# A change to a kernel

A Trainium2 kernel in Tile. Each change is traced through the code before it is run; then its result is given, and at the end why.

## The inputs

From the reference program:

~~~python
kernel_name = 'mk_decoder_preln_d4_seqx_r8_42da43'
~~~

The reference program's inputs, by name, type and shape:

~~~text
x: float32 [128, 64, 128]
ctx_1024: float32 [128, 64, 128]
mask_Bx1xSxS2_bf0: bool [128, 1, 64, 64]
L0_attn_Wq: float32 [128, 128]
L0_attn_Wk: float32 [128, 128]
L0_attn_Wv: float32 [128, 128]
L0_attn_Wo: float32 [128, 128]
L0_attn_bo: float32 [128]
L0_attn_Aq: float32 [16, 128]
L0_attn_Bq: float32 [128, 16]
L0_attn_Ak: float32 [16, 128]
L0_attn_Bk: float32 [128, 16]
L0_attn_Av: float32 [16, 128]
L0_attn_Bv: float32 [128, 16]
L0_attn_Ao: float32 [16, 128]
L0_attn_Bo: float32 [128, 16]
L0_xattn_w_q: float32 [128, 128]
L0_xattn_b_q: float32 [128]
L0_xattn_w_k: float32 [128, 128]
L0_xattn_b_k: float32 [128]
L0_xattn_w_v: float32 [128, 128]
L0_xattn_b_v: float32 [128]
L0_xattn_w_o: float32 [128, 128]
L0_xattn_b_o: float32 [128]
L0_ffn_gate_weight: float32 [64, 128]
L0_ffn_e_bias: float32 [64]
L0_ffn_w1: float32 [64, 64, 128]
L0_ffn_w2: float32 [64, 128, 64]
L0_ffn_w3: float32 [64, 64, 128]
L0_ffn_shared_gate: float32 [128, 128]
L0_ffn_shared_up: float32 [128, 128]
L0_ffn_shared_down: float32 [128, 128]
L1_attn_qkv_w: float32 [384, 128]
L1_attn_qkv_b: float32 [384]
L1_attn_proj_w: float32 [128, 128]
L1_attn_proj_b: float32 [128]
L1_attn_rel_pos_emb: float32 [255, 128]
L1_xattn_Wq: float32 [128, 128]
L1_xattn_bq: float32 [128]
L1_xattn_Wk: float32 [128, 128]
L1_xattn_bk: float32 [128]
L1_xattn_Wv: float32 [128, 128]
L1_xattn_bv: float32 [128]
L1_xattn_gamma: float32 [128]
L1_xattn_beta: float32 [128]
L1_ffn_w_gate: float32 [512, 128]
L1_ffn_w_up: float32 [512, 128]
L1_ffn_w_down: float32 [128, 512]
L2_attn_wq: float32 [128, 128]
L2_attn_wk: float32 [32, 128]
L2_attn_wv: float32 [32, 128]
L2_attn_wo: float32 [128, 128]
L2_xattn_wq: float32 [128, 128]
L2_xattn_wk: float32 [128, 128]
L2_xattn_wv: float32 [128, 128]
L2_xattn_wo: float32 [128, 128]
L2_xattn_bo: float32 [128]
L2_ffn_gate_w: float32 [16, 128]
L2_ffn_up_w: float32 [16, 512, 128]
L2_ffn_up_b: float32 [16, 512]
L2_ffn_gw: float32 [16, 512, 128]
L2_ffn_gb: float32 [16, 512]
L2_ffn_down_w: float32 [16, 128, 512]
L2_ffn_down_b: float32 [16, 128]
L2_ffn_sh_gate_w: float32 [256, 128]
L2_ffn_sh_up_w: float32 [256, 128]
L2_ffn_sh_down_w: float32 [128, 256]
L3_attn_Wq: float32 [128, 128]
L3_attn_bq: float32 [128]
L3_attn_Wk: float32 [8, 128]
L3_attn_Wv: float32 [8, 128]
L3_attn_bv: float32 [8]
L3_attn_Wo: float32 [128, 128]
L3_attn_bo: float32 [128]
L3_xattn_wq_w: float32 [128, 128]
L3_xattn_wq_b: float32 [128]
L3_xattn_wk_w: float32 [128, 128]
L3_xattn_wk_b: float32 [128]
L3_xattn_wv_w: float32 [128, 128]
L3_xattn_wv_b: float32 [128]
L3_xattn_wo_w: float32 [128, 128]
L3_xattn_wo_b: float32 [128]
L3_xattn_ln_g: float32 [128]
L3_xattn_ln_b: float32 [128]
L3_ffn_Wq: float32 [128, 128]
L3_ffn_Wk: float32 [128, 128]
L3_ffn_Wv: float32 [128, 128]
L3_ffn_Wo: float32 [128, 128]
L3_ffn_g1: float32 [128]
L3_ffn_b1: float32 [128]
L3_ffn_g2: float32 [128]
L3_ffn_b2: float32 [128]
L3_ffn_Wg: float32 [128, 8]
L3_ffn_W1: float32 [8, 128, 64]
L3_ffn_W2: float32 [8, 64, 128]
~~~

## The kernel

This version passes the check below. Parts that the changes do not touch are left out, as marked.

~~~python
from contextlib import ExitStack
import numpy as np
import concourse.bass as bass
import concourse.tile as tile
from concourse import mybir
F32 = mybir.dt.float32
BF16 = mybir.dt.bfloat16
I32 = mybir.dt.int32
U32 = mybir.dt.uint32
U8 = mybir.dt.uint8
AF = mybir.ActivationFunctionType
ALU = mybir.AluOpType
# ... lines 13 to 15 left out
P = 128
# ... lines 17 to 19 left out
G = 4
# ... lines 21 to 24 left out
RSQRT8 = float(np.float32(1.0) / np.float32(np.sqrt(8.0)))
# ... lines 26 to 47 left out
class Decoder:
    def __init__(self, ctx, tc, t, out, nt):
        self.tc, self.nc, self.t, self.out = tc, tc.nc, t, out
        self.nt, self.ng = nt, nt // G
# ... lines 52 to 63 left out
        self.causal = consts[:, 256:320]
# ... lines 65 to 89 left out
        nc.vector.tensor_copy(self.causalh, self.causal)
# ... lines 91 to 122 left out
    def three(self, rows, pool, name):
        nc = self.nc
        k, n = rows.shape
        with self.tc.tile_pool(name=f"{name}_t", bufs=1) as tp:
# ... lines 127 to 161 left out
    def norm_act(self, dst, src, stats):
# ... lines 163 to 167 left out
        for i in range(G):
            nc.scalar.activation(
                dst[:, i, :], src[:, i, :], AF.Identity, bias=nb[:, i : i + 1],
                scale=rs[:, i : i + 1],
            )
    def norm(self, dst, src, stats=None):
# ... lines 174 to 179 left out
    def turned(self, src, pool, tag, scale=None, bias=None, name="xT"):
# ... lines 181 to 185 left out
        if scale is None and bias is None:
            nc.scalar.copy(dst, ps)
        else:
            nc.scalar.activation(
                dst, ps, AF.Identity, bias=0.0 if bias is None else bias,
                scale=1.0 if scale is None else scale,
            )
        return dst
    def chain(self, name, subs, hooks=None, before=None, late=None, spare=None):
        nc, tc = self.nc, self.tc
        with ExitStack() as c:
            pool = lambda *a, **k: c.enter_context(tc.tile_pool(*a, **k))
            table = lambda: nc.scalar.preload_act_table_set("natural_log_exp_and_others")
            if before is None:
                tc.keep_in_program_order(table())
            c.enter_context(tc.manual_schedule())
            wp = pool(name=f"{name}_w", bufs=1)
            makers, subs = subs, []
            def setup():
                subs.extend(make(wp) for make in makers)
            if before is not None:
                before(setup)
                table()
            else:
                with tc.tile_pool(name=f"{name}_pw", bufs=2, space=PSUM) as self.pS:
                    setup()
            self.kept = 6 if name == "l1" else 5
            self.gp = pool(name=f"{name}_g", bufs=2)
            self.pS = pool(name=f"{name}_ps", bufs=4, space=PSUM)
            self.pT = pool(name=f"{name}_pt", bufs=1, space=PSUM)
            self.pO = pool(name=f"{name}_po", bufs=2, space=PSUM)
            ng = self.ng * len(subs)
            groups = [
                dict(subs[i // self.ng], n=i, g=i % self.ng) for i in range(ng)
            ]
            at = lambda i: groups[i] if 0 <= i < ng else None
            do = lambda f, i: f(groups[i]) if 0 <= i < ng else None
            unit = lambda u: at(u // 2)
            nu = 2 * ng
            for i, q in enumerate(groups[-self.ng :]):
                own = late if late and i >= self.ng - 2 else hooks
                q["hooks"] = {**q.get("hooks", {}), **(own or {})}
            tables, self.tables = self.tables, []
            far = max([k[1] for q in groups for k in q.get("hooks", {})] + [5])
            def feed(q):
                if q["n"] < self.ng:
                    q["fed"] = []
                    for i, table in enumerate(tables):
                        tag = ["am", "fed"][i]
                        add = self.gp.tile([P, 2 * G, S], F32, tag=tag, name=f"fed{i}")
                        add = add.rearrange("p (g a) k -> p g (a k)", g=G)
                        self.load_rows(add, table, q["g"], nc.scalar)
                        q["fed"].append(add)
            def fed(q):
                if q["n"] < self.ng:
                    xg = self.x[:, q["g"] * G : (q["g"] + 1) * G, :]
                    engine = nc.vector if q["n"] < 2 else nc.gpsimd
                    for add in q.pop("fed"):
                        engine.tensor_tensor(out=xg, in0=xg, in1=add, op=ALU.add)
            def once(f, i):
                if 0 <= i < ng and f.__name__ not in groups[i]:
                    groups[i][f.__name__] = True
                    f(groups[i])
            def hooked(half, u):
                for q in groups[max(0, (u - far) // 2) : u // 2 + 1]:
                    f = q.get("hooks", {}).get((half, u - 2 * q["n"]))
                    if f is not None:
                        f(q)
            for u in range(-10, max(nu + 6, nu + far - 1)):
                odd = u % 2
                e = u // 2
                now, then = unit(u), unit(u - 1)
                linear = now and now["kind"] == "linear"
                if odd:
                    if not linear:
                        once(self.normed, e + 3)
                else:
                    do(feed, e + 5)
                    do(fed, e + 4)
                    do(self.fetched, e + 3)
                    do(self.inner, e + 2)
                    if not linear:
                        once(self.measured, e + 3)
                hooked("a", u)
                if now:
                    self.weights(u, 0, now)
                if unit(u + 1):
                    self.maxima(u + 1, unit(u + 1))
                if then:
                    self.mix(u - 1, 1, then)
                    self.divide(u - 1, then)
                if now:
                    self.weights(u, 1, now)
                if odd:
                    do(self.finished, e - 1)
                    if linear:
                        once(self.normed, e + 3)
                    do(self.projected, e + 2)
                    do(self.biased, e + 2)
                else:
                    do(self.valued, e + 1)
                    do(self.turned_in, e + 2)
                    if linear:
                        once(self.measured, e + 3)
                hooked("b", u)
                if now:
# ... lines 292 to 298 stand in the diff
                        once(self.normed, e + 3)
                hooked("c", u)
                if spare is not None and u >= nu + 4:
                    spare(u - nu - 4)
    def place(self):
        return self.pS.tile([P, 512], F32, tag="ps", name="ps")
    def fetched(self, q):
        g = q["g"]
        if q["source"] == "ctx":
            q["srcT"] = self.gp.tile([P, W], F32, tag="cT", name="cT", bufs=3)
            self.nc.sync.dma_start(out=q["srcT"], in_=self.t["ctxT"][:, g * W : (g + 1) * W])
        if q["kind"] == "linear":
            q["um"] = self.gp.tile([P, 2 * G, S], U8, tag="um", name="um", bufs=3)
            for i in range(2):
                self.nc.sync.dma_start(
                    out=q["um"][i * S : (i + 1) * S],
                    in_=self.t["maskT"][:, g * 2 * G : (g + 1) * 2 * G, :],
                )
    def measured(self, q):
        g = q["g"]
        q["stats"] = self.stats(self.x[:, g * G : (g + 1) * G, :])
    def normed(self, q):
        g = q["g"]
        q["xn"] = self.gp.tile([P, G, P], F32, tag="xn", name="xn", bufs=self.kept)
        norm = self.norm_act if q.get("norm") == "act" else self.norm
        norm(q["xn"], self.x[:, g * G : (g + 1) * G, :], q["stats"])
        q["inner"] = q["xn"]
        if q.get("affine") is not None:
            q["stats"] = self.stats(q["xn"])
    def inner(self, q):
        if q.get("affine") is not None:
            q["inner"] = self.gp.tile([P, G, P], F32, tag="xi", name="xi", bufs=1)
            self.norm(q["inner"], q["xn"], q["stats"])
    def biased(self, q):
        if q.get("bo") is not None:
            g = q["g"]
            xg = self.x[:, g * G : (g + 1) * G, :]
            self.nc.gpsimd.tensor_tensor(out=xg, in0=xg, in1=bc(q["bo"], 1, G), op=ALU.add)
    def turned_in(self, q):
# ... lines 338 to 343 left out
        if q.get("affine") is not None:
            scale, bias = q["affine"]
            self.nc.scalar.activation(q["xT"], ps, AF.Identity, bias=bias, scale=scale)
# ... lines 347 to 350 left out
    def projected(self, q):
        nc = self.nc
        linear = q["kind"] == "linear"
        kx, qx = self.kx[q["n"] % 2], self.qx[q["n"] % 2]
        for k, src, bias, scale in (
            ("k", q["srcT"], q.get("bk"), 1.0),
            ("q", q["xT"], q.get("bq"), q["scale"] if q.get("mask") == "bias" else 1.0),
        ):
# ... lines 359 to 361 left out
            if bias is None:
                nc.scalar.activation(dst, ps, AF.Copy, scale=scale)
            else:
                nc.scalar.activation(dst, ps, AF.Identity, bias=bias, scale=scale)
            q[f"{k}T"] = dst
        q["kx"], q["qx"] = kx, qx
        if not linear:
# ... lines 369 to 375 left out
    def valued(self, q):
# ... lines 377 to 380 left out
        bv3 = q.get("bv3")
# ... lines 382 to 397 left out
        if q["kind"] == "guarded":
# ... lines 399 to 409 left out
        if q["kind"] == "linear":
# ... lines 411 to 414 left out
    def maxima(self, u, q):
        if q["kind"] == "linear":
            return
        nc = self.nc
        mask = q.get("mask")
# ... lines 420 to 422 left out
        for r in range(4):
            f = slice((r % 2) * 64, (r % 2) * 64 + 64)
            if mask == "causal":
# ... lines 426 to 429 left out
        for i in range(2):
            for s in range(2):
                for r in range(4):
                    f = slice(r * 32, (r + 1) * 32)
                    k = slice(t0 + i * P + s * S, t0 + i * P + (s + 1) * S)
                    nc.tensor.matmul(
                        ps[r][s * S : (s + 1) * S, i * 256 : (i + 1) * 256],
                        lhsT=qT[f, k], rhs=kx[f, :, k],
                        start=mask != "causal", stop=mask != "causal" or i == 1,
                    )
        m = self.sm.tile([P, 2, 4, 4], F32, name="m")
        for r in range(4):
            if mask == "bias":
# ... lines 443 to 460 left out
    def turn_maxima(self, u, q):
        if q["kind"] == "linear":
# ... lines 463 to 471 left out
    def weights(self, u, i, q):
        nc = self.nc
        mask, scale = q.get("mask"), q["scale"]
# ... lines 475 to 477 left out
        softmax = q["kind"] != "linear"
        for a in range(2):
            f = slice(a * 64, (a + 1) * 64)
            if mask == "causal":
# ... lines 482 to 485 left out
        if mask == "bias":
# ... lines 487 to 498 left out
        for s in range(2):
            for o in range(2):
                for a in range(2):
                    f = slice(a * 64, (a + 1) * 64)
                    k = slice(t0 + s * S, t0 + (s + 1) * S)
                    nc.tensor.matmul(
# ... lines 505 to 508 left out
                        start=s == 0 and mask is None,
                        stop=s == 1 and not softmax,
                    )
        if softmax:
# ... lines 513 to 522 left out
        if not softmax:
# ... lines 524 to 529 left out
            nc.vector.scalar_tensor_tensor(
                out=pa, in0=s0[:, 0:4], scalar=scale, in1=am, op0=ALU.mult, op1=ALU.add,
            )
            nc.scalar.activation(pb, s0[:, 4:8], AF.Copy, scale=scale)
# ... lines 534 to 537 left out
        nc.scalar.activation(p, s0, AF.Exp, scale=1.0 if mask == "bias" else scale)
        if q["kind"] == "guarded":
            nc.vector.tensor_scalar_max(p, p, 0.0)
    def mix(self, u, i, q):
# ... lines 542 to 556 left out
        if q["kind"] == "linear":
# ... lines 558 to 565 left out
    def divide(self, u, q):
# ... lines 567 to 573 left out
        if q["kind"] == "linear":
# ... lines 575 to 577 left out
        nc.scalar.activation(r, den, AF.Ln, bias=self.tiny if q["kind"] == "guarded" else 0.0)
        nc.scalar.activation(r, r, AF.Exp, scale=-1.0)
# ... lines 580 to 587 left out
    def finished(self, q):
# ... lines 589 to 593 left out
        bo3 = q.get("bo3")
        py = self.place().rearrange("p (i d) -> p i d", d=P)
# ... lines 596 to 627 left out
    def l0_attn(self, wp):
# ... lines 629 to 635 left out
        nc.sync.dma_start(out=b, in_=self.t["lora_BT"])
        for i, k in enumerate("qkvo"):
            ps = self.place()[:, 0:P]
            nc.tensor.matmul(ps, lhsT=a[:, i, :], rhs=b[:, i, :], start=True, stop=True)
            nc.vector.scalar_tensor_tensor(
                out=w[k], in0=ps, scalar=1.0 / 16, in1=w[k], op0=ALU.mult, op1=ALU.add
            )
        for g in range(3, self.ng):
            self.load_x(g)
        self.rel = {}
        def load(q):
            for i, k in enumerate(("rel", "rel_r")):
                if q["g"] == 2 + 4 * i:
                    rel = wp.tile([H, 8, P], F32, tag="small", name=f"{k}_sb")
                    q["rel"] = rel.rearrange("h a (b d) -> h (a b) d", d=HD)[:, 0:127, :]
                    nc.gpsimd.dma_start(out=q["rel"], in_=self.t[k])
        def table(q):
            for i, k in enumerate(("rel", "rel_r")):
                if q["g"] == 2 + 4 * i:
                    q["tab"] = wp.tile([H, 127], F32, name=f"{k}_tab")
                    nc.vector.tensor_reduce(q["tab"], q["rel"], AX.X, ALU.add)
                    self.rel[k] = self.dram.tile([H, S * 127], F32, name=f"{k}_scratch")
        def spread(q):
            for i, k in enumerate(("rel", "rel_r")):
                if q["g"] == 2 + 4 * i:
                    nc.gpsimd.dma_start(
                        out=self.rel[k].rearrange("h (t u) -> h t u", u=127), in_=bc(q["tab"], 1, S)
                    )
        return dict(
            hooks={("c", 2): load, ("c", 4): table, ("c", 5): spread},
            w=w, source="self", finish=self.add_to_x, bo=self.output_bias("L0_attn_bo", wp), scale=RSQRT8,
            kind="softmax",
        )
    def l0_xattn(self, wp):
        w = self.qkvo(["L0_xattn_w_q", "L0_xattn_w_k", "L0_xattn_w_v", "L0_xattn_w_o"], wp)
        v = self.vec
# ... lines 672 to 678 stand in the diff
        w = self.qkvo(["L1_attn_WqT", "L1_attn_WkT", "L1_attn_WvT", "L1_attn_projT"], wp)
        v = self.vec
        self.biasm = wp.tile([P, H, S], F32, name="biasm")
        both = wp.tile([P, H, S], BF16, name="bias_hm")
        low = wp.tile([P, H, S], BF16, name="bias_l")
        self.bias_t = both, low
        with self.tc.tile_pool(name="l1_bias", bufs=1) as bp:
            self.l1_biases(bp)
        bqs = wp.tile([P, 1], F32, name="bqs")
        nc.vector.tensor_scalar_mul(bqs, v["L1_attn_bq"], RSQRT8)
# ... lines 689 to 695 stand in the diff
        both, low = self.bias_t
        bias_t = pool.tile([P, H, S], F32, name="bias_t")
        for k, dst, causal in (
            ("rel", self.biasm, self.causal), ("rel_r", bias_t, self.causal_t)
        ):
            scratch = self.rel[k]
            view = scratch[:, 63 : 63 + S * 126].rearrange("h (t v) -> t h v", v=126)[:, :, 0:S]
            for s in range(2):
                nc.sync.dma_start(out=dst[s * S : (s + 1) * S], in_=view)
            nc.vector.tensor_tensor(out=dst, in0=dst, in1=bc(causal, 1, H), op=ALU.add)
        top = pool.tile([P, H, S], BF16, name="bias_h")
        nc.vector.tensor_copy(top, bias_t)
        nc.vector.tensor_copy(both[0:S], top[0:S])
        nc.vector.tensor_tensor(out=bias_t, in0=bias_t, in1=top, op=ALU.subtract)
        nc.vector.tensor_copy(top, bias_t)
        nc.vector.tensor_copy(both[S:P], top[S:P])
        nc.vector.tensor_tensor(out=bias_t, in0=bias_t, in1=top, op=ALU.subtract)
        nc.vector.tensor_copy(low, bias_t)
    def normed_add(self, q, gamma, beta):
        nc, g, z = self.nc, q["g"], q["z"]
        norm = self.norm_act if q.get("norm") == "act" else self.norm
        norm(z, z, q["z_stats"])
        nc.gpsimd.tensor_tensor(out=z, in0=z, in1=bc(gamma, 1, G), op=ALU.mult)
        nc.gpsimd.tensor_tensor(out=z, in0=z, in1=bc(beta, 1, G), op=ALU.add)
        xg = self.x[:, g * G : (g + 1) * G, :]
        nc.gpsimd.tensor_tensor(out=xg, in0=xg, in1=z, op=ALU.add)
    def l1_xattn(self, wp):
        nc = self.nc
        w = self.qkvo(["L1_xattn_WqT", "L1_xattn_WkT", "L1_xattn_WvT"], wp)
        heads = self.dram.tile([self.nt * 2, H, S * HD], F32, name="l1x_heads")
        rows = heads.rearrange("s h (r d) -> (s h r) d", d=P)
        def load(q):
            g = q["g"]
            q["z"] = self.zp.tile([P, G, P], F32, tag="z", name="z")
            nc.scalar.dma_start(
                out=q["z"], in_=rows[g * W : (g + 1) * W, :].rearrange("(t p) d -> p t d", p=P)
            )
        def add(q):
            nc.gpsimd.tensor_tensor(out=q["z"], in0=q["z"], in1=q["xn"], op=ALU.add)
        def measure(q):
            q["z_stats"] = self.stats(q["z"])
        def last(q):
            self.normed_add(q, self.spread["L1_xattn_gamma"], self.spread["L1_xattn_beta"])
        def finish(q, cxT):
            g = q["g"]
            zh = self.zh[q["n"] % 2]
            for r in range(2):
                ps = self.place().rearrange("p (d q) -> p d q", d=4)
                for d in range(4):
                    cols = self.consts[:, 4 * r + d : 4 * r + d + P : 4]
                    for i in range(G):
                        nc.tensor.matmul(
                            ps[i * 32 : (i + 1) * 32, d, :], lhsT=cols,
                            rhs=cxT[:, i * P : (i + 1) * P], start=True, stop=True,
                        )
                nc.scalar.copy(zh[:, :, 4 * r : 4 * r + 4], ps.rearrange("h d q -> h q d"))
            for i in range(G):
                k = 2 * (g * G + i)
                nc.scalar.dma_start(
                    out=heads[k : k + 2].rearrange("s h n -> h s n"),
                    in_=zh[i * 32 : (i + 1) * 32 : 2].rearrange("h (s q) d -> h s (q d)", s=2),
                )
        return dict(
# ... lines 759 to 765 stand in the diff
        return dict(
            w=w, source="self", finish=self.add_to_x, mask="causal", scale=RSQRT8, kind="softmax"
        )
    def l2_xattn(self, wp):
        w = self.qkvo(["L2_xattn_wqT", "L2_xattn_wkT", "L2_xattn_wvT", "L2_xattn_woT"], wp)
        return dict(
            w=w, source="ctx", finish=self.add_to_x, bo=self.output_bias("L2_xattn_bo", wp), scale=RSQRT8,
            kind="softmax",
        )
    def l3_attn(self, wp):
        w = self.qkvo(["L3_attn_WqT", "L3_attn_WkT", "L3_attn_WvT", "L3_attn_WoT"], wp)
        return dict(
            w=w, source="self", finish=self.add_to_x, bq=self.vec["L3_attn_bq"],
            bo=self.output_bias("L3_attn_bo", wp, w, self.vec["L3_attn_bv"]),
            scale=RSQRT8, kind="softmax",
        )
    def l3_xattn(self, wp):
        nc = self.nc
        w = self.qkvo(["L3_xattn_wqT", "L3_xattn_wkT", "L3_xattn_wvT", "L3_xattn_woT"], wp)
        def finish(q, y):
            z = q["z"] = self.zp.tile([P, G, P], F32, tag="z", name="z")
            nc.vector.tensor_tensor(out=z, in0=y, in1=q["xn"], op=ALU.add)
            q["z_stats"] = self.stats(z)
        def last(q):
            self.normed_add(q, self.spread["L3_xattn_ln_g"], self.spread["L3_xattn_ln_b"])
        dk = float(np.float32(np.sqrt(np.float16(8.0))) + np.float32(1e-8))
        return dict(
            w=w, source="ctx", finish=finish, bq=self.vec["L3_xattn_wq_b"],
            bk=self.vec["L3_xattn_wk_b"], bv3=self.row3["L3_xattn_wv_b"],
            bo3=self.row3["L3_xattn_wo_b"], scale=1.0 / dk, kind="linear",
            hooks={("b", 4): last},
        )
    def l3_inner(self, wp):
        w = self.qkvo(["L3_ffn_Wq", "L3_ffn_Wk", "L3_ffn_Wv", "L3_ffn_Wo"], wp)
        def finish(q, y):
            xo = self.zp.tile([P, G, P], F32, tag="xo", name="xo")
            self.nc.vector.tensor_tensor(out=xo, in0=y, in1=q["xn"], op=ALU.add)
            self.nc.sync.dma_start(out=self.x1[q["g"]], in_=xo)
        return dict(
            w=w, source="self", finish=finish, scale=RSQRT8, kind="softmax",
# ... lines 806 to 853 left out
    def l1_ffn(self):
# ... lines 855 to 857 left out
        with ExitStack() as c:
# ... lines 859 to 871 left out
            for g in range(self.ng):
                xg = self.x[:, g * G : (g + 1) * G, :]
                xn = sp.tile([P, G, P], F32, tag="xn", name="xn")
                self.norm(xn, xg)
# ... lines 876 to 886 left out
                for i in range(G):
# ... lines 888 to 893 left out
                    nc.scalar.activation(h[:, 0, :], pg, AF.Silu, scale=cg[:, i : i + 1])
# ... lines 895 to 918 left out
    def l3(self, before):
        nc, tc = self.nc, self.tc
        E, NC = 8, 4
        v = self.vec
        self.x1 = self.dram.tile([self.ng, P, G, P], F32, name="x1")
# ... lines 924 to 926 left out
        with ExitStack() as c:
# ... lines 928 to 940 left out
            for g in range(self.ng):
# ... lines 942 to 946 left out
                self.norm(xn, xo)
# ... lines 948 to 966 left out
                py = pY.tile([P, G, P], F32, tag="py", name="py")
# ... lines 968 to 1019 left out
    def l0_l1(self):
        nc, tc, nt = self.nc, self.tc, self.nt
        E, F = 64, 64
        rows_n = self.dram.tile([nt * P + P, P + E + 1], F32, name="l0_rows_n")
        tables = [self.dram.tile([nt * P + P, P], F32, name=f"l0_rows_y{i}") for i in range(2)]
        turned = self.dram.tile([self.ng, P, W], F32, name="l0_turned")
        with ExitStack() as c:
# ... lines 1027 to 1030 left out
            with tc.tile_pool(name="l0f_a", bufs=2) as ap:
                hooks, late = self.l0_ahead(E, sel, rows_n, tables, turned, ap)
# ... lines 1033 to 1045 left out
                self.chain("l0", [self.l0_attn, self.l0_xattn], hooks, late=late, spare=spare)
            def before(setup):
                self.l0_experts(sel, idx, rows_n, tables, turned, w, E, F, setup)
                self.tables = tables
            self.zp = pool(name="l1x_z", bufs=2)
            zh = sel.rearrange("p t e -> p (t e)").bitcast(F32)
            self.zh = [zh[:, i * W * 2 : (i + 1) * W * 2] for i in range(2)]
            self.zh = [z.rearrange("p (q d) -> p q d", d=HD) for z in self.zh]
            self.chain("l1", [self.l1_attn, self.l1_xattn], before=before)
    def l0_ahead(self, E, sel, rows_n, tables, turned, pool):
        nc, nt = self.nc, self.nt
        NG = 8
        eb = pool.tile([P, E], F32, name="eb", bufs=1)
        nc.sync.dma_start(out=eb, in_=self.t["L0_ffn_e_bias"].partition_broadcast(P))
        order = pool.tile([P, 8, 8], F32, name="order", bufs=1)
        nc.vector.tensor_scalar(
            out=order, in0=self.lower8, scalar1=1.0, scalar2=-0.5, op0=ALU.mult, op1=ALU.add
        )
        minus = pool.tile([P, 1], F32, name="minus", bufs=1)
        nc.vector.memset(minus, -1.0)
        z = pool.tile([P, P + E + 1], F32, name="zeros", bufs=1)
        nc.vector.memset(z, 0.0)
        nc.sync.dma_start(out=rows_n[nt * P :, :], in_=z)
        for table in tables:
            nc.sync.dma_start(out=table[nt * P :, :], in_=z[:, 0:P])
        def put(q, ps):
            q["ex"] = pool.tile([P, G, E], F32, tag="ex", name="ex")
            nc.scalar.activation(
                q["ex"], ps.rearrange("p (t e) -> p t e", e=E), AF.Exp, scale=-1.0
            )
            g = q["g"]
            for table in tables:
                nc.sync.dma_start(
                    out=table[g * W : (g + 1) * W, :].rearrange("(t p) d -> p t d", p=P),
                    in_=bc(z[:, 0:P], 1, G),
                )
        op = lambda o, a, b, f: nc.gpsimd.tensor_tensor(out=o, in0=a, in1=b, op=f)
        def plus_one(q):
            nc.vector.tensor_scalar(
                out=q["ex"], in0=q["ex"], scalar1=1.0, scalar2=1e37, op0=ALU.add, op1=ALU.min
            )
        def sigmoid(q):
            sr = q["sr"] = pool.tile([P, G, E + 1], F32, tag="sr", name="sr", bufs=5)
            nc.scalar.activation(sr[:, :, 0:E], q["ex"], AF.Ln)
            nc.scalar.activation(sr[:, :, 0:E], sr[:, :, 0:E], AF.Exp, scale=-1.0)
        def biased(q):
            s, ex = q["sr"][:, :, 0:E], q["ex"]
            op(ex, ex, s, ALU.mult)
            nc.gpsimd.tensor_scalar(
                out=ex, in0=ex, scalar1=-1.0, scalar2=2.0, op0=ALU.mult, op1=ALU.add
            )
            op(s, s, ex, ALU.mult)
            q["sfc"] = pool.tile([P, G, E], F32, tag="sfc", name="sfc", bufs=3)
            op(q["sfc"], s, bc(eb, 1, G), ALU.add)
            v = q["sfc"].rearrange("p t (n e) -> p (t n) e", e=8)
            q["two"] = pool.tile([P, G * NG, 7], F32, tag="two", name="two")
            op(q["two"][:, :, 0:4], v[:, :, 0:4], v[:, :, 4:8], ALU.add)
        def pairs(q):
            v = q["sfc"].rearrange("p t (n e) -> p (t n) e", e=8)
            two = q["two"]
            h4 = pool.tile([P, G * NG, 4], F32, tag="h4", name="h4")
            nc.vector.tensor_tensor(out=h4, in0=v[:, :, 0:4], in1=v[:, :, 4:8], op=ALU.max)
            h2 = pool.tile([P, G * NG, 2], F32, tag="h2", name="h2")
            nc.vector.tensor_tensor(out=h2, in0=h4[:, :, 0:2], in1=h4[:, :, 2:4], op=ALU.max)
            op(two[:, :, 4:6], h4[:, :, 0:2], h4[:, :, 2:4], ALU.add)
            op(two[:, :, 6], h2[:, :, 0], h2[:, :, 1], ALU.add)
        def groups(q):
            q["gs"] = pool.tile([P, G * NG], F32, tag="gs", name="gs")
            nc.vector.tensor_reduce(q["gs"], q["two"], AX.X, ALU.max)
        def differ(q):
            v = q["gs"].rearrange("p (t n) -> p t n", n=NG)
            q["cmp"] = pool.tile([P, G, 8, 8], F32, tag="cmp", name="cmp")
            op(q["cmp"], bc(v, 2, 8), bc(v, 3, 8), ALU.subtract)
        def compared(q):
            nc.scalar.activation(q["cmp"], q["cmp"], AF.Sign)
        def ordered(q):
            op(q["cmp"], q["cmp"], bc(order, 1, G), ALU.add)
        def signs(q):
            nc.scalar.activation(q["cmp"], q["cmp"], AF.Sign)
        def best(q):
            cmp = q["cmp"].rearrange("p t a b -> p (t a) b")
            for m in (4, 2, 1):
                op(cmp[:, :, 0:m], cmp[:, :, 0:m], cmp[:, :, m : 2 * m], ALU.add)
            gm = pool.tile([P, G * NG], F32, tag="gm", name="gm")
            nc.gpsimd.tensor_single_scalar(out=gm, in_=cmp[:, :, 0], scalar=0.0, op=ALU.is_lt)
            v = q["sfc"].rearrange("p t (n e) -> p (t n) e", e=8)
            op(v, v, bc(gm, 2, 8), ALU.mult)
        def choose(q):
            sfc = q["sfc"]
            rest = q["rest"] = pool.tile([P, G, E], F32, tag="rest", name="rest", bufs=2)
            for i in range(G):
                top = self.sm.tile([P, 8], F32, name="top8")
                nc.vector.max(out=top, in_=sfc[:, i, :])
                nc.vector.match_replace(
                    out=rest[:, i, :], in_to_replace=top, in_values=sfc[:, i, :], imm_value=-1e30
                )
        def mark(q):
            g = q["g"]
            nc.scalar.activation(
                sel[:, g * G : (g + 1) * G, :], q["rest"], AF.Relu, bias=minus, scale=-2e-30
            )
        def chosen(q):
            g = q["g"]
            nc.gpsimd.tensor_tensor(
                out=q["rest"], in0=q["sr"][:, :, 0:E], in1=sel[:, g * G : (g + 1) * G, :],
                op=ALU.mult,
            )
        def total(q):
            g = q["g"]
            sm = self.sm.tile([P, G], F32, name="wsum")
            nc.vector.tensor_reduce(sm, q["rest"], AX.X, ALU.add)
            nc.vector.tensor_scalar_add(sm, sm, 1e-20)
            nc.vector.reciprocal(sm, sm)
            nc.vector.tensor_scalar_mul(q["sr"][:, :, E], sm, 2.5)
            nc.scalar.dma_start(
                out=rows_n[g * W : (g + 1) * W, P:].rearrange("(t p) e -> p t e", p=P),
                in_=q["sr"],
            )
# ... lines 1164 to 1170 stand in the diff
            for keys in (parts, late)
        ]
    def shared(self, groups, turned, w, nsh, tiles):
        nc = self.nc
        wg, wu, wd = w
        items = [(g, k) for g in groups for k in range(nsh)]
        xT, sg = {}, {}
        def load(g):
            xT[g] = tiles("xT")
            nc.sync.dma_start(out=xT[g], in_=turned[g])
        load(items[0][0])
        for i in range(len(items) + 2):
            if i < len(items):
                g, k = items[i]
                if k == nsh - 1 and g + 1 in groups:
                    load(g + 1)
                ps = self.place()
                nc.tensor.matmul(
                    ps, lhsT=wg[:, k * P : (k + 1) * P], rhs=xT[g], start=True, stop=True
                )
                sg[g, k] = tiles("sg")
                nc.scalar.activation(sg[g, k], ps, AF.Silu)
                yield
            if 0 < i <= len(items):
                g, k = items[i - 1]
                ps = self.place()
                nc.tensor.matmul(
                    ps, lhsT=wu[:, k * P : (k + 1) * P], rhs=xT[g], start=True, stop=True
                )
                nc.vector.tensor_tensor(out=sg[g, k], in0=ps, in1=sg[g, k], op=ALU.mult)
                yield
            if i > 1 and items[i - 2][1] == nsh - 1:
                g = items[i - 2][0]
                py = self.place().rearrange("p (t d) -> p t d", d=P)
                for t in range(G):
                    for k in range(nsh):
                        nc.tensor.matmul(
                            py[:, t, :], lhsT=sg[g, k][:, t * P : (t + 1) * P], rhs=wd[:, k, :],
# ... lines 1209 to 1262 left out
    def l0_experts(self, sel, idx, rows_n, tables, turned, w, E, F, setup):
        nc, tc = self.nc, self.tc
        B = 8
        with ExitStack() as c:
# ... lines 1267 to 1272 left out
            with ExitStack() as c1:
# ... lines 1274 to 1276 left out
                pC = c1.enter_context(tc.tile_pool(name="l0e_pc", bufs=2, space=PSUM))
# ... lines 1278 to 1293 left out
            def fetch(j):
                q = pairs[j]
                q["xe"] = []
                for k in range(2):
                    xe = sp.tile([P, P + E + 1], F32, tag=f"xe{k}", name=f"xe{k}", bufs=6)
                    self.gather(xe, rows_n, idx[:, 2 * j + k : 2 * j + k + 1])
                    q["xe"].append(xe)
            def turn(j):
                q = pairs[j]
                px = pX.tile([P, 2, P], F32, tag="px", name="px")
                for k in range(2):
                    nc.tensor.transpose(px[:, k, :], q["xe"][k][:, 0:P], self.ident)
# ... lines 1306 to 1320 left out
            def result(j):
                q = pairs[j]
                w2 = weights[2 * j // B][2]
                py = pY.tile([P, 2, 512], F32, tag="py", name="py")[:, :, 0:P]
# ... lines 1325 to 1330 left out
                for k in range(2):
                    e, xe = 2 * j + k, q["xe"][k]
                    y = sp.tile([P, P], F32, tag=f"y{k}", name=f"y{k}")
                    nc.vector.tensor_scalar(
                        out=y, in0=py[:, k, :], scalar1=xe[:, P + e : P + e + 1],
                        scalar2=xe[:, P + E : P + E + 1], op0=ALU.mult, op1=ALU.mult,
                    )
                    self.scatter_add(tables[k], y, idx[:, e : e + 1])
            do = lambda f, j: f(j) if 0 <= j < n else None
            steps = self.shared(range(11, self.ng), turned, w, 1, tiles)
            for j in range(-5, n + 2):
                do(fetch, j + 3)
                do(find, j + 5)
                do(turn, j + 1)
                do(result, j - 1)
                next(steps, None)
                do(hidden, j)
                if j == n // 2:
                    setup()
                if j % (B // 2) == 1:
                    do(lambda j: load(j // (B // 2)), j + B // 2 - 1)
            for _ in steps:
                pass
    def l2_l3(self):
        nc, tc, nt = self.nc, self.tc, self.nt
        E = 16
# ... lines 1357 to 1360 left out
        turned = self.dram.tile([self.ng, P, W], F32, name="l2_turned")
        with ExitStack() as c:
# ... lines 1363 to 1366 left out
            with tc.tile_pool(name="l2f_a", bufs=2) as ap:
# ... lines 1368 to 1380 left out
                hooks = dict(zip([("c", 3), ("b", 4), ("b", 5), ("b", 6)], steps, strict=True))
                late = dict(zip([("c", 3), ("b", 4), ("c", 4), ("b", 5)], steps, strict=True))
                self.chain("l2", [self.l2_attn, self.l2_xattn], hooks, late=late)
# ... lines 1384 to 1387 left out
    def ahead(self, gate, ne, put, rows_n, turned, pool):
# ... lines 1389 to 1394 left out
        def norm(q):
            g = q["g"]
            q["fn"] = pool.tile([P, G, P], F32, tag="fn", name="fn", bufs=1)
# ... lines 1398 to 1404 left out
                nc.tensor.transpose(ps[:, i * P : (i + 1) * P], q["fn"][:, i, :], self.ident)
# ... lines 1406 to 1417 left out
        return measure, norm, turn, score
    def l2_places(self, sc, idx, cap, nb, E, cp, tp, pC, pR):
# ... lines 1420 to 1484 left out
        above = self.tile_ranks(ranks[0], range(E), pC, "big")
# ... lines 1486 to 1489 left out
        before = pC.tile([P, n], F32, tag="cnt", name="lvl_before")
        nc.tensor.matmul(before, lhsT=self.tiles_before, rhs=last, start=True, stop=True)
# ... lines 1492 to 1531 left out
        def finding(e, sp):
            h = here(e, sp)
            for i in range(2):
                for b in range(0, nb, 3):
                    find(e, h, i, b, min(3, nb - b), sp)
                    yield
        return finding
    def tile_ranks(self, mask, experts, pool, tag):
        n = len(experts)
        ps = pool.tile([P, n // 2, P], F32, tag=tag, name="tile_ranks")
        for k, e in enumerate(experts):
            self.nc.tensor.matmul(
                ps[k % 2 * S : (k % 2 + 1) * S, k // 2, :], lhsT=mask[:, :, e], rhs=self.upto,
# ... lines 1545 to 1558 left out
    def l2_experts(self, sc, idx, rows_n, tables, turned, cap, nb, E, setup):
# ... lines 1560 to 1563 left out
        with ExitStack() as c:
# ... lines 1565 to 1573 left out
            nc.sync.dma_start(out=gb, in_=self.t["L2_ffn_gb"])
            ub = cp.tile([P, E, NC], F32, name="ub")
            nc.sync.dma_start(out=ub, in_=self.t["L2_ffn_up_b"])
            db = cp.tile([P, E], F32, name="db")
            nc.sync.dma_start(out=db, in_=self.t["L2_ffn_down_bT"])
            wsg = cp.tile([P, 2 * P], F32, name="wsg")
            nc.sync.dma_start(out=wsg, in_=self.t["L2_ffn_sgT"])
            wsu = cp.tile([P, 2 * P], F32, name="wsu")
            nc.sync.dma_start(out=wsu, in_=self.t["L2_ffn_suT"])
            wsd = cp.tile([P, 2, P], F32, name="wsd")
            nc.sync.dma_start(out=wsd, in_=self.t["L2_ffn_sdT"])
            weights = {}
            def load(e):
                wg = wp.tile([P, F], F32, tag="wg", name="wg")
                nc.sync.dma_start(out=wg, in_=self.t["L2_ffn_gwT"][e])
                wu = wp.tile([P, F], F32, tag="wu", name="wu")
                nc.sync.dma_start(out=wu, in_=self.t["L2_ffn_upT"][e])
                wd = wp.tile([P, NC, P], F32, tag="wd", name="wd")
                nc.sync.dma_start(out=wd, in_=self.t["L2_ffn_downT"][e])
                weights[e] = wg, wu, wd
            load(0)
            with ExitStack() as c1:
                tp = c1.enter_context(tc.tile_pool(name="l2e_t", bufs=1))
                pC = c1.enter_context(tc.tile_pool(name="l2e_pc", bufs=1, space=PSUM))
                finding = self.l2_places(sc, idx, cap, nb, E, cp, tp, pC, pR)
            sp = pool(name="l2e_s", bufs=2)
            for _ in finding(0, sp):
                pass
            self.pS = pool(name="l2e_ps", bufs=2, space=PSUM)
            pG = pool(name="l2e_pg", bufs=2, space=PSUM)
            pU = pool(name="l2e_pu", bufs=2, space=PSUM)
            pY = pool(name="l2e_py", bufs=1, space=PSUM)
            tiles = lambda tag: sp.tile(
                [P, W], F32, tag=f"s_{tag}", name=f"s_{tag}", bufs={"xT": 2, "sg": 4}[tag]
            )
            n = E * nb // HB
            steps = [dict(e=g * HB // nb, b=g * HB % nb) for g in range(n)]
# ... lines 1611 to 1617 stand in the diff
                px = self.place().rearrange("p (k t) -> p k t", t=P)
                for k in range(HB):
                    nc.tensor.transpose(px[:, k, :], q["xe"][k][:, 0:P], self.ident)
                q["xT"] = sp.tile([P, HB, P], F32, tag="xT", name="xT")
                nc.scalar.copy(q["xT"], px)
            def hidden(q):
                e = q["e"]
                wg, wu, wd = weights[e]
                hT = q["hT"] = sp.tile([P, NC, HB, P], F32, tag="hT", name="hT", bufs=1)
                for f in range(NC):
                    pg = pG.tile([P, HB, P], F32, tag="pg", name="pg")
                    nc.tensor.matmul(
                        pg, lhsT=wg[:, f * P : (f + 1) * P], rhs=q["xT"], start=True, stop=True
                    )
                    pu = pU.tile([P, HB, P], F32, tag="pu", name="pu")
                    nc.tensor.matmul(
                        pu, lhsT=wu[:, f * P : (f + 1) * P], rhs=q["xT"], start=True, stop=True
                    )
                    sg = sp.tile([P, HB, P], F32, tag="sg", name="sg")
                    nc.scalar.activation(sg, pg, AF.Silu, bias=gb[:, e, f : f + 1])
                    nc.vector.scalar_tensor_tensor(
                        out=hT[:, f, :, :], in0=pu, scalar=ub[:, e, f : f + 1], in1=sg,
                        op0=ALU.add, op1=ALU.mult,
                    )
            def result(q):
                wd = weights[q["e"]][2]
                ps = self.place()
                for f in range(NC):
                    nc.tensor.matmul(
                        ps, lhsT=wd[:, f, :], rhs=q["hT"][:, f, :, :],
                        start=f == 0, stop=f == NC - 1,
                    )
                q["yT"] = sp.tile([P, HB * P], F32, tag="yT", name="yT", bufs=1)
                nc.scalar.activation(
                    q["yT"], ps, AF.Identity, bias=db[:, q["e"] : q["e"] + 1]
                )
            def back(q):
                e = q["e"]
                py = pY.tile([P, HB, P], F32, tag="py", name="py")
                for k in range(HB):
                    nc.tensor.transpose(py[:, k, :], q["yT"][:, k * P : (k + 1) * P], self.ident)
                for k in range(HB):
                    y = sp.tile([P, P], F32, tag=f"y{k}", name=f"y{k}", bufs=1)
                    nc.vector.tensor_scalar_mul(y, py[:, k, :], q["xe"][k][:, P + e : P + e + 1])
                    self.scatter_add(tables[k % 2], y, idx[:, e, q["b"] + k : q["b"] + k + 1])
            do = lambda f, g: f(steps[g]) if 0 <= g < n else None
# ... lines 1664 to 1674 stand in the diff
                do(result, g - 1)
                next(search, None)
                do(hidden, g)
# ... lines 1678 to 1684 stand in the diff
                    setup()
            for _ in shared:
                pass
ORDER = ["l0_l1", "l1_ffn", "l2_l3"]
def constants():
    c = np.zeros((P, 972), np.float32)
    r, k = np.arange(P), np.arange(S)
    c[:, 0:128] = np.eye(P)
    c[:, 128:256] = r[:, None] < r[None, :]
    c[:, 256:320] = np.where(r[:, None] % S >= k[None, :], 0.0, NEG)
    c[:, 320:384] = np.where(r[:, None] % S <= k[None, :], 0.0, NEG)
    head = 2 * np.arange(2)[None, :, None] + (r // S)[:, None, None]
    c[:, 384:448] = (np.arange(32)[None, None, :] // 8 == head).reshape(P, 64)
    c[:, 448:512] = (np.arange(8)[None, :] < np.arange(8)[:, None]).reshape(1, 64)
    c[:, 512:640] = r[None, :]
    c[:, 640:704] = 8192 - 128 * np.arange(64)[None, :]
    c[:, 704] = r + 1
    c[:, 705] = r + 8193
    c[:, 706:834] = r[:, None] % 16 == r[None, :] % 16
    c[:, 834:842] = r[:, None] + 128 * np.arange(8)[None, :]
    c[:, 842] = 128 * (r % S)
    c[:, 843] = 1
    c[:, 844:972] = r[:, None] % S == r[None, :] % S
    h = np.zeros((P, 768), np.float32)
    part = (r % S < 24)[:, None] & (r[:, None] % 8 == np.arange(8)[None, :])
    h[:, 0:512] = -np.repeat(part.astype(np.float32), S, axis=1)
    h[:, 512:640] = r[:, None] <= r[None, :]
    h[:, 640:768] = (r[:, None] // S == r[None, :] // S) & (r[:, None] < r[None, :])
    return c, h
def lay_out(inputs):
    i = {k: np.asarray(v) for k, v in inputs.items()}
    o = {}
    mixed = lambda a: a.reshape(-1, 4, 4, HD).transpose(0, 1, 3, 2).reshape(-1, P)
    apart = lambda a: a.reshape(-1, H // 2, 2, HD).transpose(0, 2, 1, 3).reshape(-1, P)
    o["x"] = i["x"].reshape(-1, P)
    o["ctxT"] = i["ctx_1024"].reshape(-1, P).T
    o["maskT"] = i["mask_Bx1xSxS2_bf0"].reshape(-1, S, S).transpose(2, 0, 1)
# ... lines 1722 to 1787 left out
def kernel(**inputs):
# ... lines 1789 to 1793 left out
    t = {
        k[3:]: nc.dram_tensor(k, v.shape, mybir.dt.from_np(v.dtype), kind="ExternalInput").ap()
        for k, v in arrays.items()
    }
    out = nc.dram_tensor("out", arrays["in_x"].shape, F32, kind="ExternalOutput").ap()
# ... lines 1799 to 1804 left out
~~~

## The check

Each version is built for the chip and then run in the instruction-level simulator with its race detector on. The run must end, and the outputs must be finite and agree with the reference within bounds. A version can fail by a data race, a semaphore race, a deadlock, NaN or inf, wrong values, a read of memory that it has not written, or a refusal by the build. The simulator fills memory that was never written with NaN and refuses most reads of bytes that still belong to an earlier tile. Tile gives a tile its slot at its first write; tiles of one tag take their slots in the order in which the code first writes them, while other ready work may be reordered; a deadlock over slots is found when the kernel is built.

## Change 1, to the kernel above

~~~diff
--- before.py
+++ after.py
@@ -292,7 +292,7 @@
                     self.mix(u, 0, now)
                 if unit(u + 1):
                     self.turn_maxima(u + 1, unit(u + 1))
-                if now and not linear:
+                if now and now["kind"] == "softmax" and not now.get("early"):
                     if odd:
                         once(self.measured, e + 4)
                     else:
@@ -672,7 +672,7 @@
         return dict(
             w=w, source="ctx", finish=self.add_to_x, bq=v["L0_xattn_b_q"], bk=v["L0_xattn_b_k"],
             bo=self.output_bias("L0_xattn_b_o", wp, w, v["L0_xattn_b_v"]),
-            mask="causal", scale=RSQRT8, kind="softmax", norm="act",
+            mask="causal", scale=RSQRT8, kind="softmax", norm="act", early=True,
         )
     def l1_attn(self, wp):
         nc = self.nc
@@ -689,7 +689,7 @@
         return dict(
             w=w, source="self", finish=self.add_to_x, bq=bqs, bk=v["L1_attn_bk"],
             bo=self.output_bias("L1_attn_proj_b", wp, w, v["L1_attn_bv"]),
-            mask="bias", scale=RSQRT8, kind="softmax", norm="act",
+            mask="bias", scale=RSQRT8, kind="softmax", early=True,
         )
     def l1_biases(self, pool):
         nc = self.nc
@@ -759,7 +759,6 @@
             hooks={("b", 4): load, ("a", 5): add, ("b", 5): measure, ("b", 6): last},
             w=w, source="ctx", finish=finish, bq=self.vec["L1_xattn_bq"],
             bk=self.vec["L1_xattn_bk"], bv3=self.row3["L1_xattn_bv"], kind="guarded", scale=1.0,
-            norm="act",
         )
     def l2_attn(self, wp):
         w = self.qkvo(["L2_attn_wqT", "L2_attn_wkT", "L2_attn_wvT", "L2_attn_woT"], wp)
@@ -1164,7 +1163,7 @@
         ahead = self.ahead("L0_ffn_gateT", E, put, rows_n, turned, pool)
         steps = [*ahead, plus_one, sigmoid, biased, pairs, groups, differ, compared, ordered, signs,
                  best, choose, mark, chosen, total]
-        parts = "c3 b4 b5 b6 c6 b7 b8 c8 b9 c9 b10 c10 b11 c11 c12 b13 c13 b14".split()
+        parts = "b5 b6 b7 b8 b9 a10 b10 b11 b12 c12 a13 b13 a14 b14 b15 a16 b16 b17".split()
         late = "c3 b4 c4 b5 c5 a6 b6 c6 a7 b7 c7 a8 b8 c8 a9 b9 c9 a10".split()
         return [
             {(k[0], int(k[1:])): f for k, f in zip(keys, steps, strict=True)}
@@ -1611,7 +1610,7 @@
             def fetch(q):
                 q["xe"] = []
                 for k in range(HB):
-                    xe = sp.tile([P, P + E], F32, tag=f"xe{k}", name=f"xe{k}", bufs=3)
+                    xe = sp.tile([P, P + E], F32, tag=f"xe{k}", name=f"xe{k}", bufs=5)
                     self.gather(xe, rows_n, idx[:, q["e"], q["b"] + k : q["b"] + k + 1])
                     q["xe"].append(xe)
             def turn(q):
@@ -1664,11 +1663,13 @@
             shared = self.shared(range(self.ng), turned, (wsg, wsu, wsd), 2, tiles)
             per = 2 * nb // HB
             search = iter(())
-            do(fetch, 0)
-            do(fetch, 1)
-            for g in range(-1, n + 2):
-                if (g + 1) % per == 0 and (g + 1) // per + 1 < E // 2:
-                    search = finding((g + 1) // per + 1, sp)
+            for g in range(3):
+                do(fetch, g)
+            for g in range(-2, n + 2):
+                if g >= 0:
+                    do(fetch, g + 3)
+                if (g + 2) % per == 0 and (g + 2) // per + 1 < E // 2:
+                    search = finding((g + 2) // per + 1, sp)
                 next(search, None)
                 do(turn, g + 1)
                 next(shared, None)
@@ -1678,7 +1679,6 @@
                 next(shared, None)
                 do(back, g - 1)
                 next(shared, None)
-                do(fetch, g + 2)
                 if g >= 0 and g % 2 == 1 and g // 2 + 1 < E:
                     load(g // 2 + 1)
                 if g == n // 2:
~~~

### Trace

1. Hunks in order.
- H1: the "c" lookahead (`measured` of group e+4, `normed` of group e+3) runs only for softmax units without `early`. It touches tag `xn` (bufs=`self.kept`, 6 in l1, 5 elsewhere) and reads of `self.x`.
- H2: `l0_xattn` gets `early=True`.
- H3: `l1_attn` gets `early=True` and loses `norm="act"`.
- H4: `l1_xattn` (guarded) loses `norm="act"`, which also affects `normed_add`.
- H5: new hook keys `parts` for the l0 gate steps; tags fn, ex, sr, sfc, two, gs, cmp, rest; `far`.
- H6: `xe{k}` bufs 3 to 5.
- H7, H8: the l2 expert loop fetches 3 ahead at the top of the trip, starts at g=-2 and starts searches one trip earlier; touches `idx`, `xe{k}`, `shared`.

2. H1 to H3: is every group still measured and normed before use? Without the lookahead, group n is measured at u=2(n-3) and normed at u=2(n-3)+1, by the `once` calls on `e + 3`. `inner` and `turned_in` for n come at u=2(n-2), afterwards. For u<0 `now` is None, so this path already serves groups 0 to 2. With the lookahead the calls sit at the end of u=2n-7 and 2n-6. Removing it only delays them, and `once` prevents repeats at the softmax/early boundary.

3. Does the norm read `self.x` after the earlier sub's update? `o["x"]` with `nt * P` = 8192 offsets (`8192 - 128 * arange`, `r + 8193`) gives nt=64 and ng=16. Group n=16+g is measured at u=26+2g at the latest and 25+2g at the earliest. Group g finishes at odd u with e-1=g, so u=2g+3, far earlier. `fed` for n is at u=2n-8, before 2n-6. `biased` writes `xg` at odd u with e+2=n, so u=2n-3, after the norm at 2n-5. All three orders hold.

4. `xn` slots: a later first write shortens each tile's life while bufs is unchanged. In l1x, `xn` is written at 2n-5 and last read by `add` at ("a",5), u=2n+5. The tile n+6 is written at 2n+7, so six slots are ample.

5. H3, H4: `self.norm(dst, src, stats)` takes the same arguments as `norm_act`. In `normed_add` it becomes `norm(z, z, q["z_stats"])`, in place. The l3 `last` hook calls `normed_add` without `norm`, and the output fully overlaps the input at identical addresses. The body of `norm` is left out.

6. H5: the map of steps to keys, 18 against 18 (`strict=True`): measure b5, norm b6, turn b7, score b8, plus_one b9, sigmoid a10, biased b10, pairs b11, groups b12, differ c12, compared a13, ordered b13, signs a14, best b14, choose b15, mark a16, chosen b16, total b17. All keys are distinct and ascend in (u, half). measure at 2n+5 follows `finished` at 2n+3.

7. Loop range: far=17, nu=64, so u runs to max(70,80)-1=79. `parts` applies to i<14, so n≤29 and the last hook is at 58+17=75. `late` for n=31 ends at 62+10=72. The `hooked` slice starts at (u-17)//2; for u=2n+17 that is n, which is included. The `spare` argument now reaches 79-68=11 against 76-68=8 before; its body is left out.

8. Slots among `parts` groups, two trips apart, times relative to 2n.
- ex (bufs 2): written b8, last read b10; n+2 writes at b12.
- sr (5): a10 to b17; n+5 writes at a20.
- sfc (3): b10 to b15; n+3 writes at b16.
- two (2): b10 to b12. gs: b12 to c12. cmp: c12 to b14; n+2 writes at c16.
- rest (2): b15 to b17; n+2 writes at b19.
- fn (1): written b6, transposed at b7; the next write is at b8.
Each reuse comes after the last reader.

9. The boundary, where `late` groups 30 and 31 overtake `parts` groups. Bases are 54, 56, 58 for n=27, 28, 29 and 60, 62 for n=30, 31. Late map: measure c3, norm b4, turn c4, score b5, plus_one c5, sigmoid a6, biased b6, pairs c6, groups a7, differ b7, compared c7, ordered a8, signs b8, best c8, choose a9, mark b9, chosen c9, total a10.

10. fn, one slot. n=28: norm b62, turn b63. n=29: norm at 58+6 = b64, turn at b65. n=30: norm at 60+4 = b64, turn at c64. In `hooked("b", 64)` groups go in ascending n, so fn(29) is written first and fn(30) next. The line is `q["fn"] = pool.tile([P, G, P], F32, tag="fn", name="fn", bufs=1)`. fn(30) needs the slot of fn(29), which is released only after `nc.tensor.transpose(..., q["fn"][:, i, :], self.ident)` of n=29, written at b65. The transposes of n=30 are written at c64, ahead of those, and need fn(30). Under the old keys n=29 normed at b62 and turned at b63, before b64, so this overlap is new.

11. Can reordering resolve it? The chain runs inside `tc.manual_schedule()`. If program order holds on TensorE, turn(30) at c64 waits for norm(30), norm(30) waits for the slot, and the slot waits for turn(29), queued behind turn(30). That is a cycle. If ready work is reordered, turn(29) could be pulled ahead, provided the tiles it first writes permit it. The output tiles of `turn` are in left-out lines.

12. A check that rests on printed tags alone: sfc, 3 slots. Writes: n=27 b64 (last read by choose, b69), n=28 b66 (b71), n=30 b66 (a69), n=29 b68, n=31 b68. At b68, tiles 27, 28 and 30 are all live, so sfc(29), the fourth, needs a release. The earliest readers to finish are written at a69 and b69. The GpSimd write of sfc(29) at b68 precedes `best`(30) at c68 on GpSimd, which writes sfc(30). `best`(27) is also at b68 but earlier in n, so sfc(27) waits only for VectorE choose(27) at b69. Ahead of that on VectorE is choose(30) at a69, which needs best(30), queued behind the blocked write. In program order this is a second cycle. For `rest`: 30 (a69 to a70), 27 (b69 to b71), 31 (a71), 28 (b71, after total(27)) fits. For cmp: 27 c66 to b68, 30 b67 to c68, 28 c68 after 27 is released; this fits too.

13. H6 to H8. `g // 2 + 1` loads imply two steps per expert, so per=4. finding(1) starts at g=-2 and is advanced on trips -2, -1, 0. Step 4 is fetched at the top of g=1, three trips later, the same lead as before (start at g=-1, fetch at the end of g=2 after four trips). Correction: the lead drops from four trips to three. The search yields 2·ceil(nb/3) times, and `next(search, None)` appears at least twice per trip. Three trips give six or more advances, enough for nb up to 9; nb is not printed. Step 6 needs only i=1, later still. `xe` is fetched at g-3 and last read by `back` at g+1. At the top of trip t, tiles t-1 to t+3 are live, which is five, matching bufs=5. Steps 0 to 2 come from the prologue, and the last is fetched at g=n-4. The extra trip only advances `shared` and the search earlier.

14. Weighing. The norm changes and the l2 pipeline close, apart from unseen nb and `spare`. The new `parts` keys collide with the unchanged `late` keys: fn with one slot at b64 and sfc with three at b68. Under the manual schedule each forms a cycle over slots, which is found at build time, ahead of any simulated fault. The forecast is a deadlock.

Verdict before the run: it deadlocks (chance of passing: 10 in 100).

### Result

The version deadlocked.

~~~text
DeadlockException: Deadlock detected!
Tile s_xT_13849 (needed by I-13850, InstDMACopy from kernel.py::1179) is waiting for a slot of tag 'cT' of pool 'l0_g' (bufs=3); all of that tag's slots are held by s_xT_13832, s_xT_13834, s_xT_13840.
Tile fn_13592 (needed by I-13596, InstActivation from kernel.py::169) is waiting for a slot of tag 'fn' (without tag= or offset=, a tile's tag is its name) of pool 'l0f_a' (bufs=1); all of that tag's slots are held by fn_13583.
If the tiles on a line above must be live at the same time, raise bufs= for their tag or give some of them another tag.
  line 1799, in kernel: with tile.TileContext(nc) as tc, ExitStack() as ctx:
~~~

## Trying a fix

Steps 10 and 11: fn_13592 is group 30's tile and fn_13583 group 29's, in the one `fn` slot; the s_xT lines on tag `cT` likely follow from TensorE stopping. Step 12's sfc overtaking needs mending too. This repair realigns `late` with the new `parts`.

~~~diff
--- before.py
+++ after.py
@@ -1165,5 +1165,5 @@
                  best, choose, mark, chosen, total]
         parts = "b5 b6 b7 b8 b9 a10 b10 b11 b12 c12 a13 b13 a14 b14 b15 a16 b16 b17".split()
-        late = "c3 b4 c4 b5 c5 a6 b6 c6 a7 b7 c7 a8 b8 c8 a9 b9 c9 a10".split()
+        late = "b4 b5 b6 b7 b8 a9 b9 b10 b11 c11 a12 b12 a13 b13 b14 a15 b15 b16".split()
         return [
             {(k[0], int(k[1:])): f for k, f in zip(keys, steps, strict=True)}
~~~

Each late step lies one unit before its `parts` key, so group 30 trails group 29 by one unit. At b65 turn(29) precedes norm(30); at b69 choose(27) precedes biased(30), and at b71 choose(28) precedes biased(31). The pairs for ex, two, cmp and rest also come free earlier. Group 31 ends at b78, inside the range to 79. Left are the unseen `spare`, tiles in left-out lines, and the search lead in l2 with nb unprinted. Chance of passing: 80 in 100.

The patched version passed the check.

The run confirms that the realigned `late` keys let the build order the instructions and that this version passes; it was not run on a chip. The patch cures the fault and keeps every hunk of the change. It gives up the compressed tail: groups 30 and 31 now end at b76 and b78 in place of a70 and a72. The patch moves all of the `late` keys at once, so its pass does not separate the `fn` collision from the `sfc` one, and no run tested the l2 hunks alone. The cause's reading of the s_xT line guesses at the left-out `spare`.

## Why change 1 failed

The message shows the wait: the one `fn` slot is held by one tile while the next needs it. A slot comes free only after its last reader, and inside `tc.manual_schedule()` the transposes keep program order on TensorE, so a reader written behind the waiter's own transposes cannot free it. After the change group 29's `turn` stands at b65, behind group 30's `norm` at b64 and `turn` at c64. Before the change, b4 and b5 put the last `parts` group's `turn` at b63, one unit before the next `norm`.

On a chip. The build stops while the instructions are being ordered, so no program exists and nothing reaches a chip.

The trace in hindsight. Step 10 decided it, and the result settles step 11's doubt: reordering did not free the slot. Steps 12 and 14 place the `sfc` overflow late: "At b68 ... the fourth". Tile 26 (b62 to b67) is omitted; tiles 26, 27, 28 and 30 already make four at b66. The message does not name `sfc`, and no run shows that cycle alone. No step counted `sr` at the boundary: six are live at a68 against `bufs=5`. Under the patched keys the count is five at a69 and at a71, which fits. Step 3 inferred ng=16 from constants; the collision does not depend on it. Steps 5, 7 and 13 rested on left-out lines (`norm`, `spare`) or on the unprinted `nb`; the patched version keeps the `norm` and l2 changes and passes.

To carry over. When one of two hook schedules in a software pipeline is shifted, lay out each tag's first write and last read on one time axis across the groups where the schedules meet. Count live tiles against bufs there, single-slot tags first. A count above bufs is by itself only a wait; it is a deadlock when the last reader that would free the slot stands behind work that needs the waiting tile.
